# A change to a kernel

A Trainium2 kernel in Tile. Each change is traced through the code before it is run; then its result is given, and at the end why.

## The kernel

This version passes the check below.

~~~python
import math
from contextlib import ExitStack
import concourse.bass as bass
import concourse.tile as tile
from concourse import mybir
from concourse.masks import make_identity
from concourse._compat import with_exitstack
F32 = mybir.dt.float32
BF16 = mybir.dt.bfloat16
AF = mybir.ActivationFunctionType
ALU = mybir.AluOpType
P = 128
G = 32
EPS = 1e-5
ALPHA = 0.2
NEG = -1000000000.0
MASKED = -1e30
MIN_INIT = 3e38
@with_exitstack
def kernel_body(
    ctx: ExitStack,
    tc: tile.TileContext,
    x: bass.AP,
    xt: bass.AP,
    adj: bass.AP,
    w: bass.AP,
    wt: bass.AP,
    a: bass.AP,
    wqt: bass.AP,
    wkt: bass.AP,
    wvt: bass.AP,
    wot: bass.AP,
    bq: bass.AP,
    bk: bass.AP,
    bv: bass.AP,
    bo: bass.AP,
    out: bass.AP,
):
    nc = tc.nc
    def _prelu(out, in_, bias):
        nc.scalar.activation(out, in_, AF.Identity, bias=bias)
        nc.vector.scalar_tensor_tensor(out, out, ALPHA, out, ALU.mult, ALU.max)
    B, N, F = x.shape
    F1 = w.shape[1]
    H = 8
    D = F // H
    NB = N // P
    FC = F // P
    OC = F1 // P
    NP = H // 2
    SCALE = 1.0 / math.sqrt(D)
    assert math.frexp(SCALE)[0] == 0.5 and D == 64
    const = ctx.enter_context(tc.tile_pool(name="const", bufs=1))
    io = ctx.enter_context(tc.tile_pool(name="io", bufs=1))
    act = ctx.enter_context(tc.tile_pool(name="act", bufs=1))
    prob = ctx.enter_context(tc.tile_pool(name="prob", bufs=2))
    small = ctx.enter_context(tc.tile_pool(name="small", bufs=4))
    dram = ctx.enter_context(tc.tile_pool(name="dram", bufs=2, space=bass.MemoryType.DRAM))
    ps_s = ctx.enter_context(tc.tile_pool(name="ps_s", bufs=4, space=bass.MemoryType.PSUM))
    ps_m = ctx.enter_context(tc.tile_pool(name="ps_m", bufs=4, space=bass.MemoryType.PSUM))
    ctx.enter_context(tc.manual_schedule(engines={mybir.EngineType.PE, mybir.EngineType.SP}))
    ident = const.tile([P, P], F32, name="ident")
    make_identity(nc, ident)
    eps = const.tile([P, 1], F32, name="eps")
    nc.gpsimd.memset(eps, EPS)
    w_sb = const.tile([P, FC, 2 + F1], F32, name="w_sb")
    mask0 = const.tile([P, NB, N], BF16, name="mask0")
    mask0t = const.tile([P, NB, N], BF16, name="mask0t")
    mask1 = const.tile([P, NB, N], BF16, name="mask1")
    wq_sb = const.tile([P, FC, F], F32, name="wq_sb")
    wk_sb = const.tile([P, FC, F], F32, name="wk_sb")
    wv_sb = const.tile([P, FC, F], F32, name="wv_sb")
    wo_sb = const.tile([P, FC, F], F32, name="wo_sb")
    bq_sb = const.tile([P, FC], F32, name="bq_sb")
    bqs_sb = const.tile([P, FC], F32, name="bqs_sb")
    bk_sb = const.tile([P, FC], F32, name="bk_sb")
    bv_sb = const.tile([P, FC], F32, name="bv_sb")
    bo_sb = const.tile([P, F], F32, name="bo_sb")
    st = {}
    def load_xt(b):
        xt_sb = io.tile([P, FC, N], F32, name=f"xt_{b}", tag="xt")
        src = xt[b].rearrange("(c p) n -> p c n", p=P)
        if b == 0:
            for i in range(NB):
                rows = slice(i * P, (i + 1) * P)
                nc.sync.dma_start(xt_sb[:, :, rows], src[:, :, rows])
        else:
            nc.sync.dma_start(xt_sb, src)
        st["xt", b] = xt_sb
    def load_x(b):
        x_sb = io.tile([P, NB, F], F32, name=f"x_{b}", tag="x", bufs=3)
        nc.sync.dma_start(x_sb, x[b].rearrange("(c p) f -> p c f", p=P))
        st["x1", b] = x_sb
    nc.sync.dma_start(w_sb[:, :, 2:], w.rearrange("(c p) o -> p c o", p=P))
    wt_sb = prob.tile([P, OC, F], F32, name="wt_sb", tag="pt", bufs=1)
    nc.sync.dma_start(wt_sb, wt.rearrange("(c p) f -> p c f", p=P))
    a_sb = const.tile([P, OC, 2], F32, name="a_sb")
    nc.sync.dma_start(a_sb, a)
    load_xt(0)
    adj_sb = prob.tile([P, NB, N], adj.dtype, name="adj_sb", tag="t", bufs=2)
    nc.sync.dma_start(adj_sb, adj.rearrange("(c p) n -> p c n", p=P))
    load_x(0)
    for dst, src in ((wq_sb, wqt), (wk_sb, wkt), (wv_sb, wvt)):
        nc.sync.dma_start(dst, src.rearrange("(c p) d -> p c d", p=P))
    adjp_sb = prob.tile([P, NB, N], adj.dtype, name="adjp_sb", tag="t", bufs=2)
    for g in range(4):
        nc.sync.dma_start(
            adjp_sb[g * G : (g + 1) * G],
            adj[g * P : (g + 1) * P].rearrange("(i q) n -> q i n", q=G),
        )
    nc.sync.dma_start(wo_sb, wot.rearrange("(c p) d -> p c d", p=P))
    nc.gpsimd.dma_start(bq_sb, bq)
    nc.gpsimd.dma_start(bk_sb, bk)
    with nc.allow_non_contiguous_dma(reason="512 numbers, once"):
        nc.gpsimd.dma_start(bv_sb, bv.rearrange("(c p) -> p c", p=P))
    nc.gpsimd.dma_start(bo_sb, bo.partition_broadcast(P))
    pa = ps_m.tile([P, FC, 2], F32, name="pa", tag="m")
    for c in range(FC):
        for o in range(OC):
            nc.tensor.matmul(
                pa[:, c, :],
                wt_sb[:, o, c * P : (c + 1) * P],
                a_sb[:, o, :],
                start=(o == 0),
                stop=(o == OC - 1),
            )
    nc.vector.tensor_copy(w_sb[:, :, :2], pa)
    def masks0():
        maskf = prob.tile([P, NB, N], F32, name="maskf", tag="et", bufs=1)
        for c in range(NB):
            nc.vector.tensor_scalar(
                maskf[:, c, :], adj_sb[:, c, :], -1.0, -NEG, ALU.add, ALU.mult
            )
            nc.vector.tensor_copy(mask0[:, c, :], maskf[:, c, :])
        for j in range(NB):
            pm = ps_m.tile([P, N], F32, name=f"pm_{j}", tag="m")
            for i in range(NB):
                nc.tensor.transpose(
                    pm[:, i * P : (i + 1) * P], maskf[:, i, j * P : (j + 1) * P], ident
                )
            nc.vector.tensor_copy(mask0t[:, j, :], pm)
    def masks1():
        for c in range(NB):
            nc.vector.tensor_scalar(
                mask1[:, c, :].rearrange("p (g i q) -> p i g q", g=4, i=NB),
                adjp_sb[:, c, :].rearrange("p (i g q) -> p i g q", g=4, i=NB),
                0.0,
                MASKED,
                ALU.is_equal,
                ALU.mult,
            )
        nc.vector.tensor_scalar(bqs_sb, bq_sb, SCALE, None, ALU.mult)
    def matmul_f(ps, lhs, rhs):
        for c in range(FC):
            nc.tensor.matmul(ps, lhs(c), rhs(c), start=(c == 0), stop=(c == FC - 1))
    def psum(name):
        return ps_m.tile([P, N], F32, name=name, tag="m")
    def layernorm(z, name, tiles=range(NB)):
        lo, hi = tiles[0], tiles[-1] + 1
        stats = small.tile([P, NB, 6], F32, name=f"stats_{name}", tag="stats")
        mv = small.tile([P, NB, 2], F32, name=f"mv_{name}", tag="mv")
        for i in tiles:
            nc.vector.bn_stats(stats[:, i, :], z[:, i, :])
            nc.vector.bn_aggr(mv[:, i, :], stats[:, i, :])
        rstd = small.tile([P, NB], F32, name=f"rstd_{name}", tag="rstd")
        nc.scalar.activation(rstd[:, lo:hi], mv[:, lo:hi, 1], AF.Sqrt, bias=eps)
        nc.vector.reciprocal(rstd[:, lo:hi], rstd[:, lo:hi])
        for i in tiles:
            nc.vector.tensor_scalar(
                z[:, i, :],
                z[:, i, :],
                mv[:, i, 0:1],
                rstd[:, i : i + 1],
                ALU.subtract,
                ALU.mult,
            )
    def minus_max(out, scores, mask, least):
        nc.vector.tensor_tensor_reduce(
            out=out,
            in0=scores,
            in1=mask,
            scale=-1.0,
            scalar=MIN_INIT,
            op0=ALU.add,
            op1=ALU.min,
            accum_out=least,
        )
    def transpose_blocks(t, i, src):
        nc.vector.transpose(
            t[:, :, :, i, :].rearrange("p r c q -> p c r q"),
            src.rearrange("p (c r k) -> p c r k", r=4, k=G),
        )
    def move_one(dst, t):
        for g in range(4):
            for r in range(4):
                nc.sync.dma_start(
                    dst[r * G : (r + 1) * G, g], t[g * G : (g + 1) * G, r]
                )
    def move_pair(dst, t):
        for g in range(4):
            for r in range(4):
                nc.sync.dma_start(
                    dst[r * G : (r + 1) * G, g], t[g * G : (g + 1) * G, r]
                )
    def row_of(column, ps):
        for i in range(NB):
            nc.tensor.transpose(
                ps[:, i * P : (i + 1) * P], column(i).to_broadcast([P, P]), ident
            )
    def l0_project(b, i):
        if i == 0:
            h_sb = act.tile([P, NB, F1 + 3], F32, name=f"h_{b}", tag="h")
            nc.gpsimd.memset(h_sb[:, :, F1 + 2 :], 1.0)
            st["h", b] = h_sb
        xt_sb, h_sb, z = st["xt", b], st["h", b], st["x1", b]
        ph = ps_m.tile([P, 2 + F1], F32, name=f"ph_{b}_{i}", tag="m")
        matmul_f(ph, lambda c: xt_sb[:, c, i * P : (i + 1) * P], lambda c: w_sb[:, c, :])
        nc.scalar.copy(h_sb[:, i, : F1 + 2], ph)
        nc.gpsimd.tensor_tensor(
            z[:, i, F1:], z[:, i, F1:], h_sb[:, i, 2 : F1 + 2], ALU.add
        )
    def l0_maxima(b):
        h_sb = st["h", b]
        pn = psum(f"pn_{b}")
        row_of(lambda i: h_sb[:, i, 1:2], pn)
        least = small.tile([P, NB], F32, name=f"least0_{b}", tag="least0", bufs=2)
        for i in range(NB):
            e = prob.tile([P, N], F32, name=f"e_{b}_{i}", tag="p", bufs=6)
            _prelu(e, pn, h_sb[:, i, 0:1])
            minus_max(e, e, mask0[:, i, :], least[:, i : i + 1])
        pself = psum(f"pself_{b}")
        row_of(lambda i: h_sb[:, i, 0:1], pself)
        et = prob.tile([P, NB, N], F32, name=f"et_{b}", tag="et", bufs=1)
        for j in range(NB):
            _prelu(et[:, j, :], pself, h_sb[:, j, 1:2])
            nc.gpsimd.tensor_tensor(et[:, j, :], et[:, j, :], mask0t[:, j, :], ALU.add)
        st["l0", b] = et, least
    def l0_weights(b):
        et, least = st["l0", b]
        pl = psum(f"pl_{b}")
        row_of(lambda i: least[:, i : i + 1], pl)
        for j in range(NB):
            nc.vector.tensor_tensor(et[:, j, :], et[:, j, :], pl, ALU.add)
            nc.scalar.activation(et[:, j, :], et[:, j, :], AF.Exp)
    def l0_values(b, i):
        h_sb, z = st["h", b], st["x1", b]
        et, _ = st["l0", b]
        po = ps_m.tile([P, F1 + 1], F32, name=f"po_{b}_{i}", tag="m")
        for j in range(NB):
            nc.tensor.matmul(
                po,
                et[:, j, i * P : (i + 1) * P],
                h_sb[:, j, 2:],
                start=(j == 0),
                stop=(j == NB - 1),
            )
        inv = small.tile([P, 1], F32, name=f"inv0_{b}_{i}", tag="inv0", bufs=2)
        nc.vector.reciprocal(inv, po[:, F1:])
        nc.vector.scalar_tensor_tensor(
            z[:, i, :F1], po[:, :F1], inv, z[:, i, :F1], ALU.mult, ALU.add
        )
    def l0_end(b):
        z = st["x1", b]
        layernorm(z, f"0_{b}")
        t = prob.tile([P, 4, FC, NB, G], F32, name=f"x1t_b_{b}", tag="et", bufs=1)
        for i in range(NB):
            transpose_blocks(t, i, z[:, i, :])
        x1t = act.tile([P, 4, FC, NB, G], F32, name=f"x1t_{b}", tag="x1t", bufs=2)
        move_one(x1t, t)
        st["x1t", b] = x1t
    def l0_end_first():
        z = st["x1", 0]
        for i in range(NB):
            layernorm(z, f"0_0_{i}", [i])
        for i in range(NB):
            l0_project(1, i)
        x1t = act.tile([P, 4, FC, NB, G], F32, name="x1t_0", tag="x1t", bufs=2)
        for i in range(NB):
            px = psum(f"px_{i}")
            for c in range(FC):
                cols = slice(c * P, (c + 1) * P)
                nc.tensor.transpose(px[:, cols], z[:, i, cols], ident)
            nc.scalar.copy(
                x1t[:, :, :, i, :].rearrange("p g c q -> p c g q"),
                px.rearrange("p (c g q) -> p c g q", c=FC, g=4),
            )
        st["x1t", 0] = x1t
    def add_bias(b):
        z = st["x1", b]
        for i in range(NB):
            nc.gpsimd.tensor_tensor(z[:, i, :], z[:, i, :], bo_sb, ALU.add)
    def project(b, hp, what):
        x1t = st["x1t", b]
        cols = slice(hp * P, (hp + 1) * P)
        w_t = wq_sb if what == "q" else wk_sb
        ps = psum(f"p{what}_{b}_{hp}")
        matmul_f(
            ps,
            lambda c: w_t[:, c, cols],
            lambda c: x1t[:, :, c].rearrange("p g i q -> p g (i q)"),
        )
        t = act.tile([P, N], F32, name=f"{what}_{b}_{hp}", tag=what, bufs=2)
        if what == "q":
            nc.scalar.activation(
                t, ps, AF.Identity, bias=bqs_sb[:, hp : hp + 1], scale=SCALE
            )
        else:
            nc.scalar.activation(t, ps, AF.Identity, bias=bk_sb[:, hp : hp + 1])
        st[what, b, hp] = t
    def project_v(b, i):
        x1t = st["x1t", b]
        v = act.tile([P, F], F32, name=f"v_{b}_{i}", tag="v", bufs=6)
        ps = psum(f"pv_{b}_{i}")
        matmul_f(
            ps,
            lambda c: x1t[:, i, c].rearrange("p i q -> p (i q)"),
            lambda c: wv_sb[:, c, :],
        )
        nc.scalar.copy(v, ps)
        st["v", b, i] = v
    def head_scores(b, hp, i):
        q, k = st["q", b, hp], st["k", b, hp]
        if i == 0:
            st["t", b, hp] = prob.tile(
                [P, 4, 2, FC, NB, G], F32, name=f"t_{b}_{hp}", tag="t", bufs=2
            )
            st["tot", b, hp] = small.tile(
                [P, 2, NB], F32, name=f"tot_{b}_{hp}", tag="total", bufs=3
            )
        t, total = st["t", b, hp], st["tot", b, hp]
        pss = []
        for j in range(2):
            rows = slice(j * D, (j + 1) * D)
            ps = ps_s.tile([P, N], F32, name=f"ps_{b}_{hp}_{i}_{j}", tag="s")
            nc.tensor.matmul(
                ps, q[rows, i * P : (i + 1) * P], k[rows, :], start=True, stop=True
            )
            pss.append(ps)
        pp = []
        for j in range(2):
            name = f"{b}_{hp}_{i}_{j}"
            p = prob.tile([P, N], F32, name=f"p_{name}", tag="p", bufs=6)
            least = small.tile([P, 1], F32, name=f"least_{name}", tag="least", bufs=6)
            minus_max(p, pss[j], mask1[:, i, :], least)
            nc.scalar.activation(
                p, p, AF.Exp, bias=least, scale=-1.0, accum_out=total[:, j, i : i + 1]
            )
            pp.append(p)
        for j in range(2):
            transpose_blocks(t[:, :, j], i, pp[j])
        if i == NB - 1:
            nc.vector.reciprocal(total, total)
            d = dram.tile([2, P, NB], F32, name=f"d_tot_{b}_{hp}", tag="dtot")
            nc.sync.dma_start(d.rearrange("j p i -> p j i"), total)
            inv = act.tile([P, P, NB], F32, name=f"inv_{b}_{hp}", tag="inv", bufs=2)
            for j in range(2):
                nc.gpsimd.dma_start(
                    inv[j * D : (j + 1) * D], d[j].partition_broadcast(D)
                )
            st["inv", b, hp] = inv
            pt = prob.tile([P, 4, 2, FC, NB, G], F32, name=f"pt_{b}_{hp}", tag="pt", bufs=1)
            move_pair(pt, st.pop(("t", b, hp)))
            st["pt", b, hp] = pt
    def head_values(b, hp, bank=None):
        pt, inv = st.pop(("pt", b, hp)), st.pop(("inv", b, hp))
        po = (bank or psum)(f"pav_{b}_{hp}")
        for c in range(NB):
            for j in range(2):
                head = 2 * hp + j
                nc.tensor.matmul(
                    po[j * D : (j + 1) * D, :],
                    st["v", b, c][:, head * D : (head + 1) * D],
                    pt[:, :, j, c, :, :].rearrange("p g i q -> p g (i q)"),
                    start=(c == 0),
                    stop=(c == NB - 1),
                )
        if b < B - 1:
            ot = act.tile([P, N], F32, name=f"ot_{b}_{hp}", tag="ot", bufs=6)
        else:
            if hp == 0:
                st["last"] = act.tile([P, FC, N], F32, name="ot_last", tag="x1t", bufs=2)
            ot = st["last"][:, hp, :]
        nc.vector.tensor_tensor(
            ot.rearrange("p (g i q) -> p g i q", g=4, i=NB),
            po.rearrange("p (g i q) -> p g i q", g=4, i=NB),
            inv.rearrange("p (g q) i -> p g i q", g=4),
            ALU.mult,
        )
        st["ot", b, hp] = ot
    def finish(b, i, chunks=range(FC)):
        if 0 in chunks:
            st["pf", b, i] = psum(f"pf_{b}_{i}")
        ps, z = st["pf", b, i], st["x1", b]
        for c in chunks:
            nc.tensor.matmul(
                ps,
                st["ot", b, c][:, i * P : (i + 1) * P],
                wo_sb[:, c, :],
                start=(c == 0),
                stop=(c == FC - 1),
            )
        if FC - 1 not in chunks:
            return
        nc.vector.tensor_tensor(z[:, i, :], ps, z[:, i, :], ALU.add)
        o = out[b].rearrange("(c p) f -> p c f", p=P)
        if b == B - 1:
            layernorm(z, f"1_{b}_{i}", [i])
            nc.sync.dma_start(o[:, i, :], z[:, i, :])
        elif i == NB - 1:
            layernorm(z, f"1_{b}")
            nc.sync.dma_start(o, z)
    def qk(b, hp):
        project(b, hp, "q")
        project(b, hp, "k")
    for i in range(NB):
        l0_project(0, i)
    load_xt(1)
    load_x(1)
    masks0()
    l0_maxima(0)
    l0_weights(0)
    for i in range(NB):
        l0_values(0, i)
    l0_end_first()
    masks1()
    qk(0, 0)
    project_v(0, 0)
    project_v(0, 1)
    pb = psum("pb")
    matmul_f(pb, lambda c: bv_sb[:, c : c + 1].to_broadcast([P, P]), lambda c: wo_sb[:, c, :])
    nc.vector.tensor_tensor(bo_sb, pb, bo_sb, ALU.add)
    add_bias(0)
    before = None
    for b in range(B - 1):
        for hp in range(NP):
            head_scores(b, hp, 0)
            head_scores(b, hp, 1)
            if hp == 0 and b > 0:
                for i in range(NB):
                    l0_project(b + 1, i)
            elif hp == 1:
                l0_weights(b + 1)
                project_v(b, 3)
                if b > 0:
                    finish(b - 1, 0)
            elif hp == 2 and b > 0:
                finish(b - 1, 1)
                finish(b - 1, 2)
            elif hp == 3:
                qk(b + 1, 0)
            head_scores(b, hp, 2)
            head_scores(b, hp, 3)
            if hp == 1 and b + 2 < B:
                load_xt(b + 2)
            if hp == 3 and b + 2 < B:
                load_x(b + 2)
            if before is not None:
                head_values(*before)
            before = (b, hp)
            if hp == 0:
                l0_maxima(b + 1)
                qk(b, 1)
                project_v(b, 2)
            elif hp == 1:
                l0_values(b + 1, 0)
                l0_values(b + 1, 1)
                qk(b, 2)
                l0_values(b + 1, 2)
                l0_values(b + 1, 3)
                l0_end(b + 1)
                add_bias(b + 1)
            elif hp == 2:
                qk(b, 3)
                if b > 0:
                    finish(b - 1, 3)
            else:
                project_v(b + 1, 0)
                project_v(b + 1, 1)
    b = B - 1
    def scores(hp, i):
        head_scores(b, hp, i)
        head_scores(b, hp, i + 1)
    scores(0, 0)
    qk(b, 1)
    scores(0, 2)
    head_values(b - 1, NP - 1)
    project_v(b, 2)
    scores(1, 0)
    project_v(b, 3)
    qk(b, 2)
    scores(1, 2)
    head_values(b, 0)
    qk(b, 3)
    finish(b - 1, 0)
    scores(2, 0)
    finish(b - 1, 1)
    scores(2, 2)
    head_values(b, 1)
    scores(3, 0)
    finish(b - 1, 2)
    scores(3, 2)
    finish(b - 1, 3)
    head_values(b, 2)
    for i in range(NB):
        finish(b, i, range(FC - 1))
    head_values(b, 3, lambda name: ps_s.tile([P, N], F32, name=name, tag="s"))
    for i in range(NB):
        finish(b, i, [FC - 1])
def kernel(
    x,
    adj,
    L0_gnn_W,
    L0_gnn_a,
    L1_gnn_Wq,
    L1_gnn_bq,
    L1_gnn_Wk,
    L1_gnn_bk,
    L1_gnn_Wv,
    L1_gnn_bv,
    L1_gnn_Wo,
    L1_gnn_bo,
):
    import numpy as np
    import concourse.bacc as bacc
    from concourse.bass_utils import run_bass_kernel_spmd
    x, adj, W, a, Wq, bq, Wk, bk, Wv, bv, Wo, bo = (
        np.asarray(v)
        for v in (
            x, adj, L0_gnn_W, L0_gnn_a, L1_gnn_Wq, L1_gnn_bq, L1_gnn_Wk, L1_gnn_bk,
            L1_gnn_Wv, L1_gnn_bv, L1_gnn_Wo, L1_gnn_bo,
        )
    )
    laid_out = {
        "x": x,
        "xt": x.transpose(0, 2, 1),
        "adj": adj,
        "w": W,
        "wt": W.T,
        "a": a.reshape(2, -1, P).transpose(2, 1, 0),
        "wqt": Wq.T,
        "wkt": Wk.T,
        "wvt": Wv.T,
        "wot": Wo.T,
        "bq": bq.reshape(-1, P).T,
        "bk": bk.reshape(-1, P).T,
        "bv": bv,
        "bo": bo,
    }
    nc = bacc.Bacc("TRN2", target_bir_lowering=False, num_devices=1)
    arrays, args = {}, []
    for name, v in laid_out.items():
        v = np.ascontiguousarray(v)
        arrays[f"in_{name}_dram"] = v
        args.append(
            nc.dram_tensor(
                f"in_{name}_dram", v.shape, mybir.dt.from_np(v.dtype), kind="ExternalInput"
            ).ap()
        )
    args.append(nc.dram_tensor("out_0_dram", x.shape, F32, kind="ExternalOutput").ap())
    with tile.TileContext(nc) as tc:
        kernel_body(tc, *args)
    r = run_bass_kernel_spmd(nc, [arrays], core_ids=[0])
    return r.results[0]["out_0_dram"]
~~~

## The check

Each version is built for the chip and then run in the instruction-level simulator with its race detector on. The run must end, and the outputs must be finite and agree with the reference within bounds. A version can fail by a data race, a semaphore race, a deadlock, NaN or inf, wrong values, a read of memory that it has not written, or a refusal by the build. The simulator fills memory that was never written with NaN and refuses most reads of bytes that still belong to an earlier tile. Tile gives a tile its slot at its first write; tiles of one tag take their slots in the order in which the code first writes them, while other ready work may be reordered; a deadlock over slots is found when the kernel is built.

## Change 1, to the kernel above

~~~diff
--- before.py
+++ after.py
@@ -37,9 +37,6 @@
     out: bass.AP,
 ):
     nc = tc.nc
-    def _prelu(out, in_, bias):
-        nc.scalar.activation(out, in_, AF.Identity, bias=bias)
-        nc.vector.scalar_tensor_tensor(out, out, ALPHA, out, ALU.mult, ALU.max)
     B, N, F = x.shape
     F1 = w.shape[1]
     H = 8
@@ -78,7 +75,7 @@
     bo_sb = const.tile([P, F], F32, name="bo_sb")
     st = {}
     def load_xt(b):
-        xt_sb = io.tile([P, FC, N], F32, name=f"xt_{b}", tag="xt")
+        xt_sb = prob.tile([P, FC, N], F32, name=f"xt_{b}", tag="et", bufs=1)
         src = xt[b].rearrange("(c p) n -> p c n", p=P)
         if b == 0:
             for i in range(NB):
@@ -92,17 +89,18 @@
         nc.sync.dma_start(x_sb, x[b].rearrange("(c p) f -> p c f", p=P))
         st["x1", b] = x_sb
     nc.sync.dma_start(w_sb[:, :, 2:], w.rearrange("(c p) o -> p c o", p=P))
-    wt_sb = prob.tile([P, OC, F], F32, name="wt_sb", tag="pt", bufs=1)
+    first = prob.tile([P, 8 * F], F32, name="first", tag="pt", bufs=1)
+    wt_sb = first[:, : OC * F].rearrange("p (c f) -> p c f", c=OC)
     nc.sync.dma_start(wt_sb, wt.rearrange("(c p) f -> p c f", p=P))
     a_sb = const.tile([P, OC, 2], F32, name="a_sb")
     nc.sync.dma_start(a_sb, a)
     load_xt(0)
-    adj_sb = prob.tile([P, NB, N], adj.dtype, name="adj_sb", tag="t", bufs=2)
+    adj_sb = prob.tile([P, NB, N], adj.dtype, name="adj_sb", tag="t", bufs=1)
     nc.sync.dma_start(adj_sb, adj.rearrange("(c p) n -> p c n", p=P))
     load_x(0)
     for dst, src in ((wq_sb, wqt), (wk_sb, wkt), (wv_sb, wvt)):
         nc.sync.dma_start(dst, src.rearrange("(c p) d -> p c d", p=P))
-    adjp_sb = prob.tile([P, NB, N], adj.dtype, name="adjp_sb", tag="t", bufs=2)
+    adjp_sb = act.tile([P, NB, N], adj.dtype, name="adjp_sb", tag="x1t", bufs=2)
     for g in range(4):
         nc.sync.dma_start(
             adjp_sb[g * G : (g + 1) * G],
@@ -126,7 +124,7 @@
             )
     nc.vector.tensor_copy(w_sb[:, :, :2], pa)
     def masks0():
-        maskf = prob.tile([P, NB, N], F32, name="maskf", tag="et", bufs=1)
+        maskf = first[:, 4 * F :].rearrange("p (c n) -> p c n", c=NB)
         for c in range(NB):
             nc.vector.tensor_scalar(
                 maskf[:, c, :], adj_sb[:, c, :], -1.0, -NEG, ALU.add, ALU.mult
@@ -226,13 +224,15 @@
         least = small.tile([P, NB], F32, name=f"least0_{b}", tag="least0", bufs=2)
         for i in range(NB):
             e = prob.tile([P, N], F32, name=f"e_{b}_{i}", tag="p", bufs=6)
-            _prelu(e, pn, h_sb[:, i, 0:1])
+            nc.scalar.activation(e, pn, AF.Prelu, bias=h_sb[:, i, 0:1], alpha=ALPHA)
             minus_max(e, e, mask0[:, i, :], least[:, i : i + 1])
         pself = psum(f"pself_{b}")
         row_of(lambda i: h_sb[:, i, 0:1], pself)
         et = prob.tile([P, NB, N], F32, name=f"et_{b}", tag="et", bufs=1)
         for j in range(NB):
-            _prelu(et[:, j, :], pself, h_sb[:, j, 1:2])
+            nc.scalar.activation(
+                et[:, j, :], pself, AF.Prelu, bias=h_sb[:, j, 1:2], alpha=ALPHA
+            )
             nc.gpsimd.tensor_tensor(et[:, j, :], et[:, j, :], mask0t[:, j, :], ALU.add)
         st["l0", b] = et, least
     def l0_weights(b):
@@ -322,7 +322,7 @@
         q, k = st["q", b, hp], st["k", b, hp]
         if i == 0:
             st["t", b, hp] = prob.tile(
-                [P, 4, 2, FC, NB, G], F32, name=f"t_{b}_{hp}", tag="t", bufs=2
+                [P, 4, 2, FC, NB, G], F32, name=f"t_{b}_{hp}", tag="t", bufs=1
             )
             st["tot", b, hp] = small.tile(
                 [P, 2, NB], F32, name=f"tot_{b}_{hp}", tag="total", bufs=3
@@ -450,7 +450,7 @@
                 qk(b + 1, 0)
             head_scores(b, hp, 2)
             head_scores(b, hp, 3)
-            if hp == 1 and b + 2 < B:
+            if hp == 2 and b + 2 < B:
                 load_xt(b + 2)
             if hp == 3 and b + 2 < B:
                 load_x(b + 2)
~~~

### Trace

1. Hunks in order.
- a. `_prelu` (ScalarE Identity, then VectorE mult/max) is deleted.
- b. `xt_sb` moves from pool `io`, tag "xt", to pool `prob`, tag "et", `bufs=1`.
- c. New tile `first` [P, 8*F] takes tag "pt"; `wt_sb` is its view `first[:, :OC*F]`.
- d. `adj_sb`: tag "t" drops to one slot.
- e. `adjp_sb` moves to pool `act`, tag "x1t", `bufs=2`.
- f. `maskf` leaves tag "et" and becomes `first[:, 4*F:]`.
- g. Two ScalarE `AF.Prelu` activations, `alpha=ALPHA`, write `e` and `et` from PSUM `pn` and `pself`.
- h. `t_{b}_{hp}`: tag "t", one slot.
- i. `load_xt(b + 2)` moves from `hp == 1` to `hp == 2`.

2. Sizes. H = 8 and D = 64 give F = 512, FC = 4, NP = 4. `psum` tiles [P, N] take the F-wide output in `project_v`, so N = 512, NB = 4. `z[:, i, F1:]` is added to an F1-wide slice, so F1 = 256, OC = 2. B is not printed; `load_xt(1)` needs B >= 2. The kernel runs under `tc.manual_schedule(engines={PE, SP})`; its implementation is left out of the printed lines.

3. The single "et" slot (b, f, i): order of first writes. The prologue runs:
- `load_xt(0)` writes xt_0;
- `l0_project(0, 0..3)` reads it on PE;
- `load_xt(1)` writes xt_1, and its DMA is the first write;
- `masks0()` no longer touches "et";
- `l0_maxima(0)` first writes et_0 at `activation(et[:, j, :], pself, AF.Prelu, ...)`.

So the slot goes xt_0, xt_1, et_0. xt_1 gets it once the 16 `ph` matmuls of batch 0 have read xt_0, which needs nothing later.

4. Who frees xt_1? Its only readers are `matmul_f(ph, lambda c: xt_sb[:, c, ...], ...)` in `l0_project(1, i)`, called inside `l0_end_first()`. Then et_0 cannot be written before those 16 matmuls have run.

5. What stands before them on PE? The code order is `l0_maxima(0)`, `l0_weights(0)`, `l0_values(0, i)`, `l0_end_first()`. `l0_values` issues `nc.tensor.matmul(po, et[:, j, ...], h_sb[:, j, 2:], ...)`, which reads et_0. The Trainium skill, TensorE: Matmul & The Clock Gate, states that matmuls start and end in program order. If the PE stream keeps the code's order, `po_0_0` stands ahead of `ph_1_0` and waits for et_0, while et_0 waits for `ph_1_*`. That conclusion leans on what `manual_schedule` does, so the next step tests the cycle without it.

6. Could PE run `ph_1_*` early? Tag "m" has 4 PSUM slots, and its tiles are first written in code order: pa, ph_0_0..3, pm_0..3, pn_0, pself_0, pl_0, po_0_0..3, then ph_1_0. So ph_1_0 is first written only after po_0_0..3 are. The first write of po_0_0 is the matmul with `start=(j == 0)` that reads `et[:, 0, 0:128]`. The chain is closed:
- ph_1_0 comes after po_0_0 (order of tag "m");
- po_0_0 needs et_0 written (data);
- et_0 needs the "et" slot, held by xt_1;
- xt_1 is released only after ph_1_0..3 have read it.

7. A second lock on the same loop. `h_sb = act.tile(..., tag="h")` lives in `act`, `bufs=1`. `l0_project(1, 0)` writes h_1 through `nc.gpsimd.memset(h_sb[:, :, F1 + 2:], 1.0)` and `nc.scalar.copy(h_sb[:, i, :F1 + 2], ph)`. h_1 needs h_0 released, and h_0 is read by the `po` matmuls and by the Prelu bias for et_0. This alone would block only the copies, since four `ph` banks exist; the tag order of step 6 is what blocks the matmuls. In the starting version xt_1 had its own slot and "et" passed maskf, et_0 with no reader placed later. Now no schedule satisfies step 6: a deadlock over slots.

8. Later trips of "et", for completeness. At b = 0: et_1 (hp 0, `l0_maxima(1)`), x1t_b_1 (hp 1, `l0_end(1)`), xt_2 (hp 2). At b = 1: `l0_project(2, i)` at hp 0 reads xt_2, and `l0_maxima(2)` follows it in the same trip. Reader precedes next writer, so hunk i makes the steady state sound. On the last loop trip `b + 2 < B` is false and no xt is loaded. Only the prologue load is misplaced.

9. `first` (c, f). It holds 4096 fp32, 16384 bytes per partition, equal to `pt` (4·2·4·4·32 = 4096). `wt_sb` covers elements 0..1023, written by its DMA before the `pa` matmuls read it. `maskf` covers 2048..4095, split as c = 4, n = 512, matching [P, NB, N]. Each `maskf[:, c, :]` is written by `tensor_scalar` before the copy and the transposes read it. Elements 1024..2047 are never read. The last reader is the `pm_3` transposes, long before `move_pair(pt, ...)` writes pt_0_0.

10. Tag "t" with one slot (d, h). Order: adj_sb, t_0_0, t_0_1, and so on. adj_sb is read only in `masks0`. t_0_0 is read by the 16 DMAs of `move_pair` in `head_scores(0, 0, 3)`; t_0_1 is first written after, in `head_scores(0, 1, 0)`. Does `move_pair` for t_0_1 get its "pt" slot? It needs pt_0_0 released by `head_values(0, 0)`, on PE after the scores of (0, 1, 3), needing v_0_3 from `project_v(b, 3)` earlier in that trip. t_0_2 then waits for that move; its writers are VectorE transposes later in the code than `head_values(0, 0)`. Serial, without a cycle.

11. `adjp_sb` on "x1t" (e). Two slots: adjp_sb, x1t_0, then x1t_1 from `l0_end(1)`. adjp_sb is read by `masks1()` in the prologue, which precedes `l0_end(1)`. x1t_2 takes x1t_0's slot after `qk(0, 3)`, at b = 1. `ot_last` follows `qk(b, 2)` and takes the slot of x1t_{B-2}, whose readers are done. All four partition groups of adjp_sb are written by the g loop.

12. Prelu (a, g). Input is PSUM, output and [P, 1] bias are fp32 SBUF, all legal for ScalarE. The Trainium skill, ScalarE: Activation LUTs, describes Parametric ReLU as choosing slope 1.0 or the instruction's `alpha`, which equals max(0.2·v, v). The removed VectorE op drops a ScalarE-to-VectorE wait; `minus_max` and the GpSimd add now depend on the ScalarE write directly, as read-after-write on the same tile. Whether the builder or simulator accepts `AF.Prelu` is not in the printed lines.

13. Space. Tag "xt" (8192 bytes) and one "t" slot (16384 bytes) are freed; "et" stays 8192 and "pt" 16384. The total falls.

14. Weighing. The slot cycle of step 6 holds on every schedule and is met in the prologue, at build, before any instruction is simulated. A refusal of `AF.Prelu` during tracing would come earlier, but no printed line shows one, and it ranks as only possible. Steps 8 to 11 and 13 close. The forecast is a deadlock over the "et" slot between xt_1 and et_0, reported when the kernel is built.

Verdict before the run: it deadlocks (chance of passing: 3 in 100).

### Result

The version deadlocked.

~~~text
DeadlockException: Deadlock detected!
Tile h_1_312 (needed by I-313, InstMemset from kernel.py::211) is waiting for a slot of tag 'h' of pool 'act' (bufs=1); all of that tag's slots are held by h_0_137.
Tile et_0_226 (needed by I-227, InstActivation from kernel.py::233) is waiting for a slot of tag 'et' of pool 'prob' (bufs=1); all of that tag's slots are held by xt_1_167.
If the tiles on a line above must be live at the same time, raise bufs= for their tag or give some of them another tag.
  line 560, in kernel: with tile.TileContext(nc) as tc:
~~~

## Trying a fix

Steps 4 to 6 found it: et_0_226 (I-227, line 233) waits for xt_1_167, whose readers follow po_0_0. The h_1_312 line (I-313, line 211) follows, since h_0_137 stays live. The repair must make et_0 precede xt_1, by moving the early `load_xt(1)`.

~~~diff
--- before.py
+++ after.py
@@ -415,5 +415,4 @@
     for i in range(NB):
         l0_project(0, i)
-    load_xt(1)
     load_x(1)
     masks0()
@@ -422,4 +421,5 @@
     for i in range(NB):
         l0_values(0, i)
+    load_xt(1)
     l0_end_first()
     masks1()
~~~

The slot order becomes xt_0, et_0, xt_1, et_1, with every reader placed before the next writer. The `po` matmuls release et_0 and h_0 before batch 1 needs their slots. No tile or byte is added. What remains is the single "t" slot behind the single "pt" slot, which closes on paper through `head_values`, and the simulator's treatment of `AF.Prelu`, which the deadlock kept from running. Both look likely to hold. Chance of passing: 87 in 100.

The patched version stopped with an error in the simulator.

~~~text
NotImplementedError: the simulator doesn't model ACTIVATE function Prelu
~~~

### A second try, on top of the first

The first try's cause was right: the build no longer reports a deadlock, and a second fault which that one hid now shows. The message names the ACTIVATE function `Prelu`, which the simulator does not model. Only the two activations in `l0_maxima`, writing `e` from `pn` and `et[:, j, :]` from `pself`, use `AF.Prelu`; the change put them where `_prelu` stood. Either one stops the run, so both must go. A repair has to compute max(0.2·v, v) of v = in + bias with functions the check can run. The starting version did so with `AF.Identity` and one `scalar_tensor_tensor`, and it passed. Bringing back that helper and its two calls undoes only the faulty lines of the change; the moved tiles and reduced slots stay.

~~~diff
--- before.py
+++ after.py
@@ -38,4 +38,7 @@
 ):
     nc = tc.nc
+    def _prelu(out, in_, bias):
+        nc.scalar.activation(out, in_, AF.Identity, bias=bias)
+        nc.vector.scalar_tensor_tensor(out, out, ALPHA, out, ALU.mult, ALU.max)
     B, N, F = x.shape
     F1 = w.shape[1]
@@ -225,5 +228,5 @@
         for i in range(NB):
             e = prob.tile([P, N], F32, name=f"e_{b}_{i}", tag="p", bufs=6)
-            nc.scalar.activation(e, pn, AF.Prelu, bias=h_sb[:, i, 0:1], alpha=ALPHA)
+            _prelu(e, pn, h_sb[:, i, 0:1])
             minus_max(e, e, mask0[:, i, :], least[:, i : i + 1])
         pself = psum(f"pself_{b}")
@@ -231,7 +234,5 @@
         et = prob.tile([P, NB, N], F32, name=f"et_{b}", tag="et", bufs=1)
         for j in range(NB):
-            nc.scalar.activation(
-                et[:, j, :], pself, AF.Prelu, bias=h_sb[:, j, 1:2], alpha=ALPHA
-            )
+            _prelu(et[:, j, :], pself, h_sb[:, j, 1:2])
             nc.gpsimd.tensor_tensor(et[:, j, :], et[:, j, :], mask0t[:, j, :], ALU.add)
         st["l0", b] = et, least
~~~

Every ScalarE function left, `Identity`, `Exp`, `Sqrt` and the copy, ran in the version that passed, so this message cannot return. The VectorE step works in place on `e` and `et` and takes no slot. It writes et_0 before the mask add and the `po` matmuls, so the slot order of the first try holds. The remaining risk is a value or race fault from the shared "et", "t" or "x1t" slots, which no simulation has yet reached. Chance of passing: 93 in 100.

The patched version passed the check.

The run confirms that the moved `load_xt(1)` and the restored `_prelu` pass together; no run tested the second without the first, and the patched version was not run on a chip. The patch cures the slot deadlock. The first try said that a repair must place et_0 before xt_1; that is too strict, since a slot apart from et_0's for xt_1, as in the starting kernel, also breaks the cycle, at the cost of 8192 bytes per partition. It gives up xt_1's load ahead of `masks0()` and the single-instruction Prelu, both calls of which are mended. The restored `_prelu` answers a simulator limit, and shows no fault of `AF.Prelu` on a chip.

## Why change 1 failed

The deciding rule is Tile's, stated in part with the check: a tile takes its slot at its first write, tiles of one tag in code order, and holds it until its last use finishes. The starting kernel made the same early load safely, because the tag "xt" in `io` held only the xt tiles.

The second fault follows another rule: the check can pass only a version whose functions the simulator models, even where the build accepts them.

On a chip. The build stops while the instructions are being ordered, so no program exists and nothing reaches a chip.

The trace in hindsight. Steps 4 and 6 decided it, and they hold: the first try changed only the place of `load_xt(1)`, and the build then went through. Step 5 rested on the unprinted `manual_schedule`; step 6 avoided it. The "h" wait of step 7 needed no repair of its own, since it went away with the "et" cycle. That step said that only the copies would be blocked; the message shows the memset of h_1, its first write, waiting too. Step 12 left open whether the simulator accepts `AF.Prelu`; the first try's run answered that it does not. Step 14 considered a refusal only during tracing, but it came after the build. Steps 8 to 11 and 13 agree with the patched version, which keeps those tags and the `hp == 2` load and passed.

To carry over. When a tile is moved onto a tag that other tiles use, list that tag's first writes in code order, prologue included, and count its slots. Check that each holder's last use does not depend, directly or through the order of another tag, on the tile that takes the slot next.
